# A change to a kernel

A Trainium2 kernel in raw Bass. Each change is traced through the code before it is run; then its result is given, and at the end why.

## The inputs

The reference program's inputs, by name, type and shape:

~~~text
x: float32 [2, 1024, 256]
ctx_1024: float32 [2, 77, 256]
mask_BxS2_bk0: bool [2, 77]
g_xattn: float32 [1]
g_ffn: float32 [1]
L0_xattn_W: float32 [256, 256]
L0_xattn_b: float32 [256]
L0_ffn_w_router: float32 [256, 8]
L0_ffn_fc1_w: float32 [8, 256, 512]
L0_ffn_fc2_w: float32 [8, 256, 256]
L0_ffn_gate_w: float32 [256, 512]
L0_ffn_up_w: float32 [256, 512]
L0_ffn_down_w: float32 [512, 256]
~~~

## The kernel

This version passes the check below. Parts that the changes do not touch are left out, as marked.

~~~python
import concourse.bass as bass
from concourse import mybir
from contextlib import ExitStack
F32 = mybir.dt.float32
F32R = mybir.dt.float32r
BF16 = mybir.dt.bfloat16
I32 = mybir.dt.int32
U8 = mybir.dt.uint8
ALU = mybir.AluOpType
ACT = mybir.ActivationFunctionType
X = mybir.AxisListType.X
P = 128
B, S, D = 2, 1024, 256
J = 77
E, I = 8, 256
F = 512
TOK = B * S
NT = TOK // P
TB = S // P
NG = 8
GT = NT // NG
GN = GT * P
K = D // P
FC = F // P
NS = 4
SN = TOK // NS
ST = SN // P
UNITS = NS * FC
REGION = TOK + P
PAD_ROW = E * REGION
ROW = D + 4
N_TILES = (2 * TOK + E * (P - 1)) // P
# ... lines 33 to 35 left out
SCH = 6
WCH = 3 * E
CHUNKS = SCH + WCH
SLOTS = 4
LOADS = 8
# ... lines 41 to 49 stand in the diff
    parts = nc.dram_tensor("parts", [2 * TOK, D], F32).ap()
    x_v = x.rearrange("b (p t) d -> b p t d", t=TB)
    out_v = out.rearrange("b (p t) d -> b p t d", t=TB)
    parts_v = parts.rearrange("(k b p t) d -> k b p t d", k=2, b=B, t=TB)
    with ExitStack() as ctx:
        here = [16640]
        def at_byte(name, shape, dt, byte):
            return nc.alloc_sbuf_tensor_at(name, shape, dt, offset=byte)
        def sb(name, shape, dt=F32):
            n = 1
            for d in shape[1:]:
                n *= d
            n *= 2 if dt is BF16 else 1 if dt is U8 else 4
            h = at_byte(name, shape, dt, here[0])
            here[0] += (n + 31) // 32 * 32
            return h
        def sem(name):
            return ctx.enter_context(nc.semaphore(name))
        ew_hi_at = here[0]
# ... lines 69 to 71 left out
        sw_at = here[0]
        sw_hi = sb("sw_hi", [P, SCH, 512], F32R)
        sw_lo = sb("sw_lo", [P, SCH, 512], F32R)
        acc = sb("acc", [P, NT, D])
        hrows_at = here[0]
        hrows = sb("hrows", [P, NT, ROW])
        ht_hi_at = here[0]
        ht_hi = sb("ht_hi", [P, K, TOK], F32R)
        ht_lo_at = here[0]
# ... lines 81 to 86 left out
        a1 = ew_hi_at + 12 * 2048
        xn = [at_byte(f"xn{i}", [P, GT, D], F32, a1 + 2048 * i) for i in range(2)]
        xt = [at_byte(f"xt{i}", [P, K, GN], F32, a1 + 4096 + 2048 * i) for i in range(2)]
        xp = [at_byte(f"xp{i}", [P, K, GN], F32, a1 + 8192 + 2048 * i) for i in range(2)]
        wt = at_byte("wt", [P, K, D], F32, a1 + 12288)
        y_sb_ = at_byte("y_ctx", [J, B, D], F32, a1 + 14336)
        yT = at_byte("yT", [P, K, B * J], F32, a1 + 16384)
        yp = at_byte("yp", [P, K, B * J], F32, a1 + 17664)
        a2 = a1 + 18944
        s_in = [at_byte(f"s_in{i}", [P, GT, J], F32, a2 + 640 * i) for i in range(2)]
        eT = [at_byte(f"eT{i}", [J, GN], F32, a2 + 1280 + 1024 * i) for i in range(2)]
        mbias = at_byte("mbias", [P, B, J], F32, a2 + 3328)
        mrow = at_byte("mrow", [P, B, J], U8, a2 + 3968)
        a3 = ew_hi_at + 8 * 2048
        lgx = at_byte("lgx", [P, HT, 2 * E], F32, a3)
        lg = at_byte("lg", [P, HT, E], F32, a3 + 512)
        qa = at_byte("qa", [P, HT, E], F32, a3 + 768)
        oh = at_byte("oh", [P, 2, HT, E], F32, a3 + 1024)
        place = at_byte("place", [P, HT, E], F32, a3 + 1536)
        q = at_byte("q", [P, 2, HT, E], F32, a3 + 1792)
        cmp9 = at_byte("cmp9", [P, N_TILES, E + 1], F32, a3 + 4096)
# ... lines 108 to 116 stand in the diff
        sm = sb("sm", [P, SMALL])
        bcol = sm[:, 2:2 + K]
        wr_raw = sm[:, 2 + K:].rearrange("p (k e) -> p k e", e=E)
# ... lines 120 to 123 left out
        st1 = sb("st1", [P, NT, 6])
        mv1 = sb("mv1", [P, NT, 2])
        nm1 = sb("nm1", [P, NT])
        ve1 = sb("ve1", [P, NT])
        rs1 = sb("rs1", [P, NT])
        st2 = sb("st2", [P, NT, 6])
        mv2 = sb("mv2", [P, NT, 2])
        nm2 = sb("nm2", [P, NT])
        ve2 = sb("ve2", [P, NT])
        rs2 = sb("rs2", [P, NT])
        nb2 = sb("nb2", [P, NT])
        s_max = sb("s_max", [P, NT])
        s_sum = sb("s_sum", [P, NT])
        s_inv = sb("s_inv", [P, NT])
        s_coef = sb("s_coef", [P, NT])
        pick = sb("pick", [P, NT, E], BF16)
        mx = sb("mx", [P, 2, NT])
        idx = sb("idx", [P, 2, NT])
        i_low = sb("i_low", [P, NT])
        low_first = sb("low_first", [P, NT])
        wsm = sb("wsm", [P, 4, NT])
        slotf = sb("slotf", [P, 2, HT])
        slot = sb("slot", [P, NH, 2, HT], I32)
        e_m8 = sb("e_m8", [P, E])
        e_reg = sb("e_reg", [P, E])
        tix = sb("tix", [P, N_TILES])
        e9 = sb("e9", [P, E + 1])
        down3 = sb("down3", [P, SLOTS])
        cnt = sb("cnt", [P, E])
        cnti = sb("cnti", [P, 3, E], I32)
        cum = sb("cum", [P, 5, E])
        turns_f = sb("turns_f", [P, 2, SLOTS])
        turns_i = sb("turns_i", [P, 2, SLOTS], I32)
# ... lines 157 to 162 stand in the diff
        dst = sb("dst", [P, N_TILES], I32)
        w_t = sb("w_t", [P, N_TILES])
        pad_rows = sb("pad_rows", [P, ROW])
# ... lines 166 to 172 stand in the diff
            xt_ps xt xp_ps xp sc_ps sc_in sc_max sc_exp eT_ps eT mt_ps s_inv coef resid stats2 mean2 pre2 pow2 rstd2 h_ready
# ... lines 174 to 180 stand in the diff
        chunk_in = [sem(f"chunk_in{i}") for i in range(CHUNKS // 2)]
        tile_in = [sem(f"tile_in{i}") for i in range(LOADS)]
        part_out = [sem(f"part_out{i}") for i in range(SLOTS)]
        low_in = [sem(f"low_in{g}") for g in range(NS)]
        high_in = [sem(f"high_in{g}") for g in range(NS)]
        def after(eng, name, value):
            if not (isinstance(value, int) and value <= 0):
                eng.wait_ge(s[name], value)
# ... lines 189 to 194 left out
        def batch_of(g):
            return g // (NG // B)
        def chunk_bufs(i):
            c = ORDER[i]
            raw_, hi_, lo_ = (sw_raw, sw_hi, sw_lo) if c < SCH else (ew_raw, ew_hi, ew_lo)
# ... lines 200 to 206 stand in the diff
            after(eng, "chunk_h", i + 1)
            raw_, hi_, lo_ = chunk_bufs(i)
            eng.tensor_tensor(out=lo_, in0=raw_, in1=hi_.bitcast(F32), op=ALU.subtract)\
                .then_inc(s["chunk_lp" if by_pool(i) else "chunk_lv"], 1)
        block = ctx.enter_context(nc.Block())
        @block.sync
        def _(sp):
            def load_x(g):
                b, t = g // (NG // B), GT * (g % (NG // B))
                sp.dma_start(acc[:, GT * g:GT * g + GT, :], x_v[b, :, t:t + GT, :]).then_inc(x_in[g], 16)
            load_x(0)
            sp.dma_start(sm[:], small).then_inc(small_in, 16)
            sp.dma_start(mrow[:], mask).then_inc(mask_in, 16)
            load_x(1)
            sp.wait_ge(x_in[0], 16)
            for g in range(2, NG):
                load_x(g)
            for i in range(0, CHUNKS, 2):
                c = ORDER[i]
                to = sw_raw[:, c:c + 2, :] if c < SCH else ew_raw[:, c - SCH:c - SCH + 2, :]
                sp.dma_start(to, chunks[c:c + 2].rearrange("c p n -> p c n")).then_inc(chunk_in[i // 2], 16)
            after(sp, "const_r", 6)
            sp.dma_start(rows[PAD_ROW:PAD_ROW + P, :], pad_rows[:]).then_inc(s["pads"], 16)
            after(sp, "tb", 2)
            for e in range(E):
                c = sp.value_load(cnti[0:1, 0, e:e + 1], min_val=0, max_val=TOK)
# ... lines 233 to 245 stand in the diff
                     for p in range(SLOTS)]
                for p in range(SLOTS):
                    sp.wait_ge(part_out[p], n[p])
                for g in range(NS):
                    b, t = g // (NS // B), ST * (g % (NS // B))
                    sp.dma_start(buf[:, ST * g:ST * g + ST, :], parts_v[part, b, :, t:t + ST, :])\
# ... lines 252 to 258 stand in the diff
            pool.memset(half[:], -0.5).then_inc(s["const_m"], 1)
            pool.wait_ge(s["const_i"], 1)
            pool.affine_select(out=ident[:], in_=ident[:], compare_op=ALU.not_equal, fill=1.0, base=0,
                               pattern=[[-1, P]], channel_multiplier=1).then_inc(s["const_i"], 1)
            pool.wait_ge(s["const_m"], 1)
            pre = {"1": 0, "2": 0}
            def rstd(which, sl, ve, mv, nm, rs):
                n = sl.stop - sl.start
                pool.tensor_scalar(ve[:, sl], mv[:, sl, 1], EPS, None, ALU.add).then_inc(s["pre" + which], 1)
                pool.tensor_scalar(nm[:, sl], mv[:, sl, 0], -1.0, None, ALU.mult).then_inc(s["pre" + which], 1)
# ... lines 269 to 274 left out
            def norm_first(g):
                after(pool, "rstd1", g + 1)
                after(pool, "xt_ps", g - 1)
                for j in range(GT):
                    i = GT * g + j
                    pool.tensor_scalar(xn[g % 2][:, j, :], acc[:, i, :], nm1[:, i:i + 1], rs1[:, i:i + 1],
                                       ALU.add, ALU.mult).then_inc(s["xn_ready"], 1)
            def rstd_second(g):
# ... lines 283 to 286 left out
                pool.tensor_tensor(out=nb2[:, sl], in0=nm2[:, sl], in1=rs2[:, sl], op=ALU.mult).then_inc(s["rstd2"], 1)
# ... lines 288 to 300 left out
            pool.iota(hrows[:, :, D].rearrange("p (b t) -> p b t", b=B), pattern=[[S, B], [1, TB]], base=0,
                      channel_multiplier=TB, allow_small_or_imprecise_dtypes=True).then_inc(s["const_r"], 1)
            pool.memset(pad_rows[:, 0:D], 0.0).then_inc(s["const_r"], 1)
            pool.memset(pad_rows[:, D:D + 1], NOWHERE).then_inc(s["const_r"], 1)
            pool.memset(pad_rows[:, D + 1:ROW], 0.0).then_inc(s["const_r"], 3)
            def weigh(h):
                sl = slice(HT * h, HT * h + HT)
# ... lines 308 to 313 left out
                pool.tensor_scalar(i_low[:, sl], low_first[:, sl], 0.0, float(E), ALU.min, ALU.add).then_inc(s["wts"], 1)
                pool.tensor_scalar(wsm[:, 0, sl], low_first[:, sl], 0.0, 2.0, ALU.is_lt, ALU.mult).then_inc(s["wts"], 1)
                pool.wait_ge(s["wts"], 6 * h + 4)
                pool.tensor_tensor(out=hrows[:, sl, D + 1], in0=i_low[:, sl], in1=idx[:, 1, sl], op=ALU.add)\
                    .then_inc(s["fields"], 1)
                pool.tensor_scalar(wsm[:, 0, sl], wsm[:, 0, sl], -1.0, None, ALU.add).then_inc(s["wts"], 1)
                pool.wait_ge(s["wts"], 6 * h + 5)
                pool.tensor_tensor(out=wsm[:, 2, sl], in0=wsm[:, 0, sl], in1=wsm[:, 1, sl], op=ALU.mult)\
                    .then_inc(s["wts"], 1)
            def weight_fields(h):
                sl = slice(HT * h, HT * h + HT)
                after(pool, "tg_half", 2)
                after(pool, "w_tanh", h + 1)
                pool.tensor_scalar(hrows[:, sl, D + 2], wsm[:, 3, sl], tgh[:, 0:1], tgh[:, 0:1], ALU.mult, ALU.add)\
# ... lines 328 to 341 stand in the diff
                        in_=hrows[:, HT * h + i, :], in_offset=None, bounds_check=PAD_ROW - 1, oob_is_err=False,
                    ).then_inc(s["scattered"], 16)
            done = 0
            for t in range(NG + 2):
# ... lines 346 to 350 left out
                    rstd_second(t - 2)
                for i in range(done, done + chunks_at(t)):
                    cut_lo(pool, i)
# ... lines 354 to 363 stand in the diff
                pool.indirect_dma_start(
                    out=parts, out_offset=bass.IndirectOffsetOnAxis(ap=dst[:, t:t + 1], axis=0),
                    in_=y_out[:, t % SLOTS, :], in_offset=None, bounds_check=2 * TOK - 1, oob_is_err=False,
                ).then_inc(part_out[t % SLOTS], 16)
        @block.scalar
        def _(a):
# ... lines 370 to 373 left out
                return a.activation(out_, in_, ACT.Identity).then_inc(s[name], 1)
            def cut_hi(i):
                a.wait_ge(chunk_in[i // 2], 16)
# ... lines 377 to 383 stand in the diff
            hi(wr[:, :, 0:E], wr_raw, "wr_h")
            def context_relu():
                after(a, "yp_ps", 1)
                for o in range(K):
                    a.activation(yp[:, o, :], bank[7][:, o * B * J:(o + 1) * B * J], ACT.Relu, bias=bcol[:, o:o + 1])\
                        .then_inc(s["yp_r"], 1)
            def copy_xt(g):
                after(a, "xt_ps", g + 1)
                after(a, "xp_ps", K * (g - 1))
                hi(xt[g % 2][:], bank[0][:], "xt")
# ... lines 394 to 418 left out
            def silu(n):
                after(a, "gate_ps", n + 1)
                after(a, "act_l", n - 1)
                a.activation(act[:, n % 2, :], GU[n % 2][0][:], ACT.Silu).then_inc(s["sil"], 1)
            def silu_hi(n):
                after(a, "prod", n + 1)
                after(a, "dn_ps", n - 1)
                hi(act_hi[:, n % 2, :], act[:, n % 2, :], "act_h")
            def weight_tanh(h):
                sl = slice(HT * h, HT * h + HT)
                after(a, "wts", 6 * (h + 1))
                a.activation(wsm[:, 3, sl], wsm[:, 2, sl], ACT.Tanh, scale=0.5).then_inc(s["w_tanh"], 1)
            done = 0
            for t in range(NG):
# ... lines 433 to 444 left out
                for i in range(done, done + chunks_at(t)):
                    cut_hi(i)
                done += chunks_at(t)
            norm_second(NG - 3)
            turn_h(NG - 3)
# ... lines 450 to 456 stand in the diff
            silu_hi(0)
            cut_hi(IN_A - 1)
            norm_second(NG - 1)
            weight_tanh(0)
            silu(2)
            silu_hi(1)
# ... lines 463 to 476 stand in the diff
                hi(m_xt_hi[:, p, :], M_X[p][:, 0:D], "xT_h")
            def m_silu(t, p):
                after(a, "h1_ps", t + 1)
                after(a, "aT_ps", t - 1)
                a.activation(act[:, p, 0:I], M_H[p][:, 0:I], ACT.Silu).then_inc(s["m_sil"], 1)
            def m_a(t, p):
                after(a, "aT_ps", t + 1)
                after(a, "y2_ps", t - 1)
                hi(act_hi[:, p, 0:I], M_A[p][:, 0:I], "aT_h")
            def m_y(t, p):
                after(a, "y2_ps", t + 1)
                after(a, "w_f", t + 1)
                if t >= SLOTS:
# ... lines 490 to 505 stand in the diff
                m_silu(t, t % 2)
                m_a(t - 1, 1 - t % 2)
                if t + 2 < N_TILES:
                    m_x(t + 2, t % 2)
                m_y(t - 2, t % 2)
# ... lines 511 to 520 stand in the diff
            def lo(out_, in_, hi_, name):
                return TT(out_, in_, hi_.bitcast(F32), ALU.subtract).then_inc(s[name], 1)
            def stats_first(g):
                v.wait_ge(x_in[g], 16)
                for j in range(GT):
                    v.bn_stats(st1[:, GT * g + j, :], acc[:, GT * g + j, :]).then_inc(s["stats1"], 1)
                v.wait_ge(s["stats1"], GT * g + GT)
                for j in range(GT):
                    ins = v.bn_aggr(mv1[:, GT * g + j, :], st1[:, GT * g + j, :])
                ins.then_inc(s["mean1"], 1)
            def softmax_in(g):
                after(v, "sc_ps", g + 1)
                after(v, "eT_ps", g - 1)
                TT(s_in[g % 2][:], bank[2][:, 0:GT * J].rearrange("p (t j) -> p t j", t=GT),
                   bc_mid(mbias[:, batch_of(g), :], GT), ALU.add).then_inc(s["sc_in"], 1)
# ... lines 536 to 538 left out
            def softmax_out(g):
# ... lines 540 to 543 left out
                TS(s_coef[:, sl], s_inv[:, sl], tg[:, 0:1], None, ALU.mult).then_inc(s["coef"], 1)
            def residual(g):
                after(v, "mt_ps", g + 1)
                after(v, "coef", g + 1)
                for j in range(GT):
                    i = GT * g + j
                    STT(out=acc[:, i, :], in0=bank[4][:, j * D:j * D + D], scalar=s_coef[:, i:i + 1], in1=acc[:, i, :],
                        op0=ALU.mult, op1=ALU.add).then_inc(s["resid"], 1)
            def stats_second(g):
                for j in range(GT):
                    after(v, "resid", GT * g + j + 1)
                    v.bn_stats(st2[:, GT * g + j, :], acc[:, GT * g + j, :]).then_inc(s["stats2"], 1)
                after(v, "stats2", GT * g + GT)
                for j in range(GT):
                    ins = v.bn_aggr(mv2[:, GT * g + j, :], st2[:, GT * g + j, :])
                ins.then_inc(s["mean2"], 1)
            def turn_h(g):
                after(v, "ht_h", g + 1)
                sl = slice(g * GN, (g + 1) * GN)
                lo(ht_lo[:, :, sl], bank[5][:].rearrange("p (k n) -> p k n", k=K), ht_hi[:, :, sl], "ht_l")
            def product(n):
                after(v, "sil", n + 1)
                after(v, "up_ps", n + 1)
                TT(act[:, n % 2, :], act[:, n % 2, :], GU[n % 2][1][:], ALU.mult).then_inc(s["prod"], 1)
            def product_lo(n):
                after(v, "act_h", n + 1)
# ... lines 570 to 578 stand in the diff
            stats_first(1)
            v.wait_ge(mask_in, 16)
            TS(mbias[:], mrow[:], -BIG, None, ALU.mult).then_inc(s["mask_b"], 1)
# ... lines 582 to 584 left out
            TS(tgh[:, 0:1], tg[:, 1:2], 0.5, None, ALU.mult).then_inc(s["tg_half"], 1)
            TS(tgh[:, 1:2], tg[:, 1:2], -1.0 / TOK, None, ALU.mult).then_inc(s["tg_half"], 1)
            n = {"rt": 0, "tb": 0}
            def then(ins, name="rt"):
                ins.then_inc(s[name], 1)
                n[name] += 1
                v.wait_ge(s[name], n[name])
            def read_logits(h):
                after(v, "lg_ps", (NG // NH) * (h + 1))
                lp = bank[6][:, HT * h * 2 * E:HT * (h + 1) * 2 * E].rearrange("p (t e) -> p t e", e=2 * E)
                v.tensor_copy(lgx[:], lp).then_inc(s["lg_read"], 1)
            def top(h, k):
                sl = slice(HT * h, HT * h + HT)
                then(v.tensor_reduce(mx[:, k, sl], lg[:], X, ALU.max))
                then(TT(qa[:], lg[:], bc_last(mx[:, k, sl], E), ALU.is_equal))
                then(TT(qa[:], qa[:], bc_mid(e_m8[:], HT), ALU.mult))
                then(v.tensor_reduce(idx[:, k, sl], qa[:], X, ALU.min))
                then(TT(oh[:, k], bc_mid(e_m8[:], HT), bc_last(idx[:, k, sl], E), ALU.is_equal))
            def first_choice(h):
                after(v, "lg_read", h + 1)
                then(TT(lg[:], lgx[:, :, 0:E], lgx[:, :, E:2 * E], ALU.add))
                top(h, 0)
            def second_choice(h):
                sl = slice(HT * h, HT * h + HT)
                then(STT(out=lg[:], in0=oh[:, 0], scalar=-BIG, in1=lg[:], op0=ALU.mult, op1=ALU.add))
                top(h, 1)
                TT(pick[:, sl, :], oh[:, 0], oh[:, 1], ALU.add).then_inc(s["picked"], 1)
            def slots(h, ps):
                after(v, "rank_ps", h + 1)
                rk = ps[:, 0:HT * E].rearrange("p (t e) -> p t e", e=E)
                TT(place[:], rk, bc_mid(e_reg[:], HT), ALU.add).then_inc(s["placed"], 1)
                after(v, "placed", h + 1)
                then(TT(q[:].rearrange("p k t e -> p k (t e)"), oh[:].rearrange("p k t e -> p k (t e)"),
                        bc_mid(place[:].rearrange("p t e -> p (t e)"), 2), ALU.mult))
# ... lines 619 to 626 stand in the diff
                    residual(t - 2)
                    stats_second(t - 2)
                if 0 <= t - 1:
# ... lines 630 to 651 left out
            product(0)
            product_lo(0)
            slots(0, bank[7])
            product(1)
            product_lo(1)
            turn_h(NG - 1)
            product(2)
            product_lo(2)
            read_logits(1)
            first_choice(1)
# ... lines 662 to 675 stand in the diff
            then(TS(cnti[:, 1, :], cnt[:], float(P - 1), None, ALU.add), "tb")
            then(TS(cnti[:, 2, :], cnti[:, 1, :], 7, None, ALU.arith_shift_right), "tb")
            then(v.tensor_copy(cum[:, 0, :], cnti[:, 2, :]), "tb")
            product(6)
            for i, d in enumerate((1, 2, 4)):
                v.tensor_copy(cum[:, i + 1, 0:d], cum[:, i, 0:d]).then_inc(s["tb"], 1)
                n["tb"] += 1
                then(TT(cum[:, i + 1, d:E], cum[:, i, d:E], cum[:, i, 0:E - d], ALU.add), "tb")
            for k in range(2):
                TS(turns_f[:, k, :], down3[:], cum[:, 3, E - 2 + k:E - 1 + k], None, ALU.add).then_inc(s["tb"], 1)
            n["tb"] += 2
            product_lo(6)
            cut_later(6)
            v.wait_ge(s["tb"], n["tb"])
            then(v.tensor_copy(turns_i[:], turns_f[:]), "tb")
            TS(turns_n[:], turns_i[:], 2, 4, ALU.arith_shift_right, ALU.logical_shift_left).then_inc(s["tiles_known"], 1)
# ... lines 692 to 697 stand in the diff
            v.memset(cmp9b[:, :, E], float(PAD_ROW)).then_inc(s["tb"], 1)
            n["tb"] += 1
            then(STT(out=cmp9b[:, :, 0:E], in0=bc_last(tix[:], E), scalar=float(P), in1=bc_mid(cum[:, 2, :], N_TILES),
                     op0=ALU.mult, op1=ALU.add), "tb")
            product_lo(7)
            cut_later(7)
            then(TT(cmp9[:], bc_mid(e9[:], N_TILES), bc_last(t_exp[:], E + 1), ALU.is_equal), "tb")
# ... lines 705 to 716 stand in the diff
            def m_dst(t):
                i = t % LOADS
                v.wait_ge(tile_in[i], 16 * (t // LOADS + 1))
                TS(dst_tmp[:, t:t + 1], hrows[:, i, D + 1:D + 2], t_exp[:, t:t + 1], float(TOK),
                   ALU.not_equal, ALU.mult).then_inc(s["dst_t"], 1)
                after(v, "dst_t", t + 1)
                TT(dst[:, t:t + 1], dst_tmp[:, t:t + 1], hrows[:, i, D:D + 1], ALU.add).then_inc(s["dst_f"], 1)
                STT(out=w_t[:, t:t + 1], in0=dst_tmp[:, t:t + 1], scalar=hrows[:, i, D + 3:D + 4],
                    in1=hrows[:, i, D + 2:D + 3], op0=ALU.mult, op1=ALU.add).then_inc(s["w_f"], 1)
            def m_prod(t, p):
                after(v, "m_sil", t + 1)
                TT(act[:, p, 0:I], act[:, p, 0:I], M_H[p][:, I:2 * I], ALU.mult).then_inc(s["m_prod"], 1)
# ... lines 729 to 745 stand in the diff
            for t in range(2, N_TILES):
                m_prod(t, t % 2)
                m_a(t - 1, 1 - t % 2)
                if t + 2 < N_TILES:
# ... lines 750 to 765 stand in the diff
            full_ = slice(None)
            def mm3(ps, lhs, rhs, n, first=True, last=True, lone=True):
                i, total, ins = 0, 3 * n, None
                for k in range(n):
                    (lh, ll), (rh, rl) = lhs(k), rhs(k)
                    for a, b in ((lh, rh), (lh, rl), (ll, rh)):
                        ins = pe.matmul(ps, a, b, start=first and i == 0, stop=last and i == total - 1,
# ... lines 773 to 778 stand in the diff
                for k in range(K):
# ... lines 780 to 786 stand in the diff
                for k in range(K):
                    for j in range(GT):
                        ins = pe.transpose(bank[0][:, k * GN + j * P:k * GN + j * P + P],
                                           xn[g % 2][:, j, k * P:(k + 1) * P], ident[:])
                ins.then_inc(s["xt_ps"], 1)
            def project(g):
                after(pe, "xt", g + 1)
                after(pe, "xp", K * g)
                for o in range(K):
                    for k in range(K):
                        ins = pe.matmul(BP[o][:, 0:GN], wt[:, k, o * P:o * P + P], xt[g % 2][:, k, :],
                                        start=k == 0, stop=k == K - 1)
                    ins.then_inc(s["xp_ps"], 1)
            def scores(g):
# ... lines 801 to 803 left out
                for j in range(GT):
                    for k in range(K):
                        ins = pe.matmul(bank[2][:, j * J:(j + 1) * J], xp[g % 2][:, k, j * P:j * P + P],
                                        yp[:, k, b * J:(b + 1) * J], start=k == 0, stop=k == K - 1)
                ins.then_inc(s["sc_ps"], 1)
            def turn_e(g):
                after(pe, "sc_exp", GT * (g + 1))
                after(pe, "eT", g)
                for j in range(GT):
                    ins = pe.transpose(bank[3][0:J, j * P:(j + 1) * P], s_in[g % 2][:, j, :], ident[:])
                ins.then_inc(s["eT_ps"], 1)
            def matched(g):
# ... lines 816 to 818 left out
                for j in range(GT):
                    ins = pe.matmul(bank[4][:, j * D:j * D + D], eT[g % 2][:, j * P:j * P + P], y_sb_[:, b, :],
                                    start=True, stop=True)
                ins.then_inc(s["mt_ps"], 1)
            def turn_h(g):
                after(pe, "h_ready", GT * (g + 1))
                after(pe, "ht_l", g)
                for k in range(K):
                    for j in range(GT):
                        ins = pe.transpose(bank[5][:, k * GN + j * P:k * GN + j * P + P],
                                           hrows[:, GT * g + j, k * P:(k + 1) * P], ident[:])
                ins.then_inc(s["hT_ps"], 1)
            def router(g):
                after(pe, "ht_l", g + 1)
                for j in range(GT):
                    i = GT * g + j
                    at_ = i * 2 * E
                    for k in range(K):
                        pe.matmul(bank[6][:, at_:at_ + 2 * E], ht_hi[:, k, i * P:(i + 1) * P], wr[:, k, :],
                                  start=k == 0, stop=False, skip_group_check=True)
                        ins = pe.matmul(bank[6][:, at_:at_ + E], ht_lo[:, k, i * P:(i + 1) * P], wr[:, k, 0:E],
                                        start=False, stop=k == K - 1, skip_group_check=True)
                ins.then_inc(s["lg_ps"], 1)
            def rank(h, ps):
                after(pe, "picked", h + 1)
                last = h == NH - 1
                here_ = HT * h
                pe.matmul(ps[:, 0:HT * E], before[:], pick[:, here_:here_ + HT, :].rearrange("p t e -> p (t e)"),
                          start=True, stop=False, skip_group_check=True)
                for j in range(here_ + HT if last else HT - 1):
                    t0 = max(0, j + 1 - here_)
                    t1 = HT + 1 if last else HT
                    ins = pe.matmul(ps[:, t0 * E:t1 * E].rearrange("p (t e) -> p t e", e=E), ones[:],
                                    bc_mid(pick[:, j, :], t1 - t0), start=False, stop=t1 == t0 + 1,
                                    skip_group_check=True)
                ins.then_inc(s["rank_ps"], 1)
            def gate_up(n):
                g, f = n // FC, n % FC
                after(pe, "ht_l", (SN // GN) * (g + 1))
                after(pe, "chunk_lp", 4)
                after(pe, "prod", n - 1)
                for ps, c, name in ((GU[n % 2][0], 0, "gate_ps"), (GU[n % 2][1], 2, "up_ps")):
                    mm3(ps[:], lambda k: both(sw_hi, sw_lo, full_, c + k, slice(f * P, f * P + P)),
                        lambda k: both(ht_hi, ht_lo, full_, k, slice(g * SN, (g + 1) * SN)), K).then_inc(s[name], 1)
            def down(n):
# ... lines 864 to 879 stand in the diff
                    pe.wait_ge(y_in, 16)
                if t == 4:
# ... lines 882 to 898 left out
            gate_up(0)
# ... lines 900 to 906 left out
            gate_up(1)
            after(pe, "const_c", 2)
            rank(0, bank[7])
            router(NG - 2)
            gate_up(2)
            turn_h(NG - 1)
            after(pe, "resid", NT)
# ... lines 914 to 920 stand in the diff
                    rank(1, bank[5])
            def m_turn_x(t, p):
# ... lines 923 to 925 left out
                for k in range(K):
                    ins = pe.transpose(M_X[p][:, k * P:(k + 1) * P], hrows[:, i, k * P:(k + 1) * P], ident[:])
                ins.then_inc(s["xT_ps"], 1)
            def expert_of(t):
                return nc.values_load(t_w[0:1, bass.ds(t, 1)], engines=(mybir.EngineType.PE,), min_val=0,
                                      max_val=E - 1, skip_runtime_bounds_check_because="t_w is held to 0..E-1")
            def weights(e, c, lo_, hi_):
                return tuple(at(w, 3 * e + c)[:, lo_:hi_] for w in (ew_hi, ew_lo))
# ... lines 934 to 939 stand in the diff
                after(pe, "m_prod", t + 1)
                after(pe, "aT_l", t - 1)
                for k in range(K):
                    ins = pe.transpose(M_A[p][:, k * P:(k + 1) * P], act[:, p, k * P:(k + 1) * P], ident[:])
                ins.then_inc(s["aT_ps"], 1)
            def m_down(t, p, e):
                after(pe, "aT_l", t + 1)
                after(pe, "y_sb", t - 1)
                mm3(M_Y[p][:, 0:D], lambda k: both(act_hi, act_lo, full_, p, slice(k * P, k * P + P)),
# ... lines 949 to 975 stand in the diff
                if t + 2 < N_TILES:
                    m_turn_x(t + 2, p)
                m_down(t - 2, p, e[t - 2])
                if t + 1 < N_TILES:
                    e.append(expert_of(t + 1))
                    m_up(t + 1, 1 - p, e[t + 1])
# ... lines 982 to 987 stand in the diff
    from concourse import mybir as _mybir
    from concourse.bass_utils import run_bass_kernel_spmd as _run
    get = lambda name: _np.ascontiguousarray(inputs[name])
    nc = _bacc.Bacc("TRN2", target_bir_lowering=False, num_devices=1)
    ctx = get("ctx_1024")
    by_part = lambda a: a.reshape(a.shape[0] // P, P, -1).transpose(1, 0, 2)
    small = _np.concatenate([
        _np.broadcast_to(get("g_xattn").reshape(1, 1), (P, 1)), _np.broadcast_to(get("g_ffn").reshape(1, 1), (P, 1)),
        get("L0_xattn_b").reshape(K, P).T, by_part(get("L0_ffn_w_router")).reshape(P, K * E)], axis=1)
    up = lambda a: a.reshape(-1, P, 512)
    down = lambda a: a.reshape(-1, 2, P, D).transpose(0, 2, 1, 3).reshape(-1, P, 512)
    fc1, fc2 = get("L0_ffn_fc1_w"), get("L0_ffn_fc2_w")
    ew = _np.concatenate([fc1.reshape(E, K, P, 512), down(fc2).reshape(E, 1, P, 512)], axis=1).reshape(WCH, P, 512)
    arrays = {
        "x": get("x"),
        "ctx_t": by_part(ctx.transpose(2, 0, 1).reshape(D, B * J)),
        "ctx": ctx.transpose(1, 0, 2),
        "mask": _np.broadcast_to(get("mask_BxS2_bk0")[None], (P, B, J)),
        "small": small,
        "W_t": by_part(get("L0_xattn_W").T),
        "chunks": _np.concatenate([up(get("L0_ffn_gate_w")), up(get("L0_ffn_up_w")), down(get("L0_ffn_down_w")), ew]),
# ... lines 1009 to 1016 left out
~~~

## The check

Each version is built for the chip and then run in the instruction-level simulator with its race detector on. The run must end, and the outputs must be finite and agree with the reference within bounds. A version can fail by a data race, a semaphore race, a deadlock, NaN or inf, wrong values, a read of memory that it has not written, or a refusal by the build. The simulator fills memory that was never written with NaN and refuses most reads of bytes that still belong to an earlier tile. The race detector takes semaphore waits and drains, with what follows from them, as order. Queue order serves between TensorE's matmuls and transposes, except in the row-tile case below; on another engine it does not order a compute instruction's write after an earlier compute instruction's read, whatever the distance. It also counts as data races, when nothing orders them, two engines on one PSUM bank and 32-partition quadrant, reads included; two matmuls from different row tiles of one tiling mode into one bank and quadrant; and two Pool instructions in which different Q7 cores both read or both write the same 16 partitions, the cores being counted from each operand's start partition. A wait on an engine's compute instruction covers its earlier compute instructions. Most reads of SBUF or PSUM bytes last written under another tensor's name are refused, padding included.

## Change 1, to the kernel above

~~~diff
--- before.py
+++ after.py
@@ -41,9 +41,12 @@
 SMALL = 2 + K + K * E
 NH = 2
 HT = NT // NH
-IN_A = 9
-BY_POOL = 11
-LATER = {5: 1, 6: 2, 7: 1, 8: 2, 9: 1, 10: 3, 11: 3, 12: 2, 13: 1, 14: 3}
+IN_A = 8
+HELD = FC
+U0 = UNITS - HELD
+LATE_E = 3
+LATE = range(SCH + 3 * (E - LATE_E) - 4, CHUNKS - 4)
+LATER = {3: 1, 4: 1, 5: 2, 6: 1, 7: 1, 8: 2, 9: 2, 10: 3}
 ORDER = list(range(SCH + 8)) + list(range(SCH + 12, CHUNKS)) + list(range(SCH + 8, SCH + 12))
 def build(nc, x, ctx_t, ctx_in, mask, small, W_t, chunks, out):
     rows = nc.dram_tensor("rows", [PAD_ROW + P, ROW], F32).ap()
@@ -108,9 +111,9 @@
         cmp9b = at_byte("cmp9b", [P, N_TILES, E + 1], F32, a3 + 4096 + 1408)
         m_xt_hi = at_byte("m_xt_hi", [P, 2, D], F32R, ht_hi_at)
         m_xt_lo = at_byte("m_xt_lo", [P, 2, D], F32R, ht_hi_at + 2048)
-        y_out = at_byte("y_out", [P, SLOTS, D], F32, ht_hi_at + 4096)
-        low_buf = at_byte("low_buf", [P, NT, D], F32, sw_at)
-        high_buf = at_byte("high_buf", [P, NT, D], F32, ht_lo_at)
+        y_out = at_byte("y_out", [P, SLOTS, D], F32, ht_hi_at + 8192)
+        low_buf = at_byte("low_buf", [P, NT, D], F32, ew_hi_at)
+        high_buf = at_byte("high_buf", [P, NT, D], F32, ew_hi_at + 16384)
         ident = sb("ident", [P, P])
         ones = sb("ones", [P, P], BF16)
         before = sb("before", [P, P], BF16)
@@ -157,6 +160,8 @@
         turns_n = sb("turns_n", [P, 2, SLOTS], I32)
         t_exp = sb("t_exp", [P, N_TILES])
         t_w = sb("t_w", [P, N_TILES], I32)
+        t_needf = sb("t_needf", [P, N_TILES])
+        t_need = sb("t_need", [P, N_TILES], I32)
         t_off = sb("t_off", [P, N_TILES], I32)
         t_offf = sb("t_offf", [P, N_TILES])
         dst_tmp = sb("dst_tmp", [P, N_TILES])
@@ -166,7 +171,7 @@
         assert here[0] <= 229376, here[0]
         bank = [ctx.enter_context(nc.psum_tensor(f"bank{i}", [P, 512], F32)) for i in range(8)]
         GU = ((bank[0], bank[1]), (bank[2], bank[3]))
-        BD = ((bank[4], bank[7]), (bank[4], bank[7]), (bank[5], bank[6]), (bank[4], bank[7]))
+        BD = ((bank[4], bank[7]), (bank[5], bank[6]), (bank[4], bank[7]), (bank[4], bank[7]))
         BP = (bank[1], bank[7])
         M_H, M_Y, M_A, M_X = (bank[0], bank[1]), (bank[4], bank[7]), (bank[2], bank[3]), (bank[5], bank[6])
         names = """const_i const_c const_r const_m stats1 mean1 pre1 rstd1 xn_ready yp_ps yp_r tanh_g tg_half mask_b wr_h wr_l
@@ -174,7 +179,7 @@
             hT_ps ht_h ht_l lg_ps lg_read rt picked rank_ps placed wts w_sign w_tanh fields slots scattered pads tb tiles_known
             chunk_h chunk_lp chunk_lv gate_ps up_ps sil prod act_h act_l dn_ps dn_added
             xT_ps xT_h xT_l h1_ps m_sil m_prod aT_ps aT_h aT_l y2_ps y_sb dst_t dst_f w_f
-            low_added done outs""".split()
+            low_added done last_ps outs""".split()
         s = {n: sem(n) for n in names}
         x_in = [sem(f"x_in{g}") for g in range(NG)]
         small_in, wt_in, yT_in, y_in, mask_in = (sem(n) for n in ("small_in", "wt_in", "yT_in", "y_in", "mask_in"))
@@ -200,7 +205,7 @@
             c = c if c < SCH else c - SCH
             return raw_[:, c, :], hi_[:, c, :], lo_[:, c, :]
         def by_pool(i):
-            return i < BY_POOL
+            return i < IN_A or i in LATE
         def chunks_at(slot_):
             return 1 if 1 <= slot_ <= IN_A else 0
         def cut_lo(eng, i):
@@ -233,13 +238,12 @@
                 sp.dma_start(rows[bass.ds(c + e * REGION, P), :], pad_rows[:]).then_inc(s["pads"], 16)
             after(sp, "pads", 16 * (E + 1))
             after(sp, "scattered", 16 * 2 * NT)
-            after(sp, "tiles_known", 3)
+            after(sp, "tiles_known", 4)
             for t in range(N_TILES):
                 after(sp, "xT_ps", t - LOADS + 1)
                 after(sp, "w_f", t - LOADS + 1)
                 off = sp.value_load(t_off[0:1, t:t + 1], min_val=0, max_val=PAD_ROW)
                 sp.dma_start(hrows[:, t % LOADS, :], rows[bass.ds(off, P), :]).then_inc(tile_in[t % LOADS], 16)
-            after(sp, "dn_ps", UNITS)
             for part, landed, buf in ((0, low_in, low_buf), (1, high_in, high_buf)):
                 least = (TOK if part == 0 else 2 * TOK) // P // SLOTS
                 n = [sp.value_load(turns_n[0:1, part, p:p + 1], min_val=16 * least, max_val=16 * N_TILES)
@@ -252,7 +256,9 @@
                         .then_inc(landed[g], 16)
             for p in range(SLOTS):
                 sp.wait_ge(part_out[p], 16 * ((N_TILES + SLOTS - 1 - p) // SLOTS))
-            after(sp, "outs", 16 * NS)
+            after(sp, "dn_added", TOK // P)
+            sp.dma_start(out_v[B - 1, :, TB - 2:TB, :], acc[:, NT - 2:NT, :]).then_inc(s["outs"], 16)
+            after(sp, "outs", 16 * (NS + 1))
         @block.gpsimd
         def _(pool):
             pool.memset(ident[:], 0.0).then_inc(s["const_i"], 1)
@@ -328,14 +334,12 @@
                     .then_inc(s["fields"], 1)
                 pool.tensor_scalar(hrows[:, sl, D + 3], wsm[:, 3, sl], tgh[:, 1:2], None, ALU.mult)\
                     .then_inc(s["fields"], 1)
-            def scatter(h):
+            def scatter(h, n0, n1):
                 after(pool, "h_ready", HT * (h + 1))
                 after(pool, "fields", 3 * (h + 1))
                 after(pool, "const_r", 6)
                 after(pool, "slots", h + 1)
-                for n in range(2 * HT):
-                    if h == 0 and n in (5, 12):
-                        cut_lo(pool, IN_A + (n > 5))
+                for n in range(n0, n1):
                     k, i = n % 2, n // 2
                     pool.indirect_dma_start(
                         out=rows, out_offset=bass.IndirectOffsetOnAxis(ap=slot[:, h, k, i:i + 1], axis=0),
@@ -354,10 +358,13 @@
                 done += chunks_at(t)
             weigh(0)
             weight_fields(0)
-            scatter(0)
+            scatter(0, 0, HT)
             weigh(1)
+            scatter(0, HT, 2 * HT)
             weight_fields(1)
-            scatter(1)
+            scatter(1, 0, 2 * HT)
+            for i in LATE:
+                cut_lo(pool, i)
             for t in range(N_TILES):
                 after(pool, "dst_f", t + 1)
                 after(pool, "y_sb", t + 1)
@@ -377,7 +384,7 @@
                 if i == IN_A:
                     after(a, "mt_ps", NG)
                 if i == CHUNKS - 4:
-                    after(a, "tiles_known", 3)
+                    after(a, "tiles_known", 4)
                 hi(chunk_bufs(i)[1], chunk_bufs(i)[0], "chunk_h")
             a.wait_ge(small_in, 16)
             a.activation(tg[:], sm[:, 0:2], ACT.Tanh).then_inc(s["tanh_g"], 1)
@@ -450,7 +457,6 @@
             softmax_exp(NG - 1)
             silu(0)
             copy_eT(NG - 1)
-            cut_hi(IN_A - 2)
             norm_second(NG - 2)
             turn_h(NG - 2)
             silu(1)
@@ -463,14 +469,14 @@
             turn_h(NG - 1)
             silu_hi(2)
             i = IN_A
-            for n in range(3, UNITS - 1):
+            for n in range(3, U0 - 1):
                 silu(n)
-                for i in range(i, min(i + 2, CHUNKS)):
+                if n == 5:
+                    weight_tanh(1)
+                for i in range(i, min(i + 3, CHUNKS)):
                     cut_hi(i)
                 i = min(i + 1, CHUNKS)
                 silu_hi(n)
-                if n == 6:
-                    weight_tanh(1)
             def m_x(t, p):
                 after(a, "xT_ps", t + 1)
                 after(a, "h1_ps", t - 1)
@@ -490,16 +496,16 @@
                     a.wait_ge(part_out[t % SLOTS], 16 * (t // SLOTS))
                 a.activation(y_out[:, t % SLOTS, :], M_Y[p][:, 0:D], ACT.Identity, scale=w_t[:, t:t + 1])\
                     .then_inc(s["y_sb"], 1)
-            silu(UNITS - 1)
+            silu(U0 - 1)
             m_x(0, 0)
             m_x(1, 1)
-            silu_hi(UNITS - 1)
-            after(a, "act_l", UNITS - 1)
+            silu_hi(U0 - 1)
+            after(a, "act_l", U0 - 1)
             m_silu(0, 0)
-            after(a, "act_l", UNITS)
+            after(a, "act_l", U0)
             m_silu(1, 1)
             m_x(2, 0)
-            after(a, "dn_ps", UNITS)
+            after(a, "dn_ps", U0)
             m_a(0, 0)
             m_x(3, 1)
             for t in range(2, N_TILES):
@@ -511,10 +517,25 @@
             m_a(N_TILES - 1, (N_TILES - 1) % 2)
             for t in (N_TILES - 2, N_TILES - 1):
                 m_y(t, t % 2)
-            for g in range(NS):
+            def send(g):
                 after(a, "done", g + 1)
                 b, t = g // (NS // B), ST * (g % (NS // B))
                 a.dma_start(out_v[b, :, t:t + ST, :], acc[:, ST * g:ST * g + ST, :]).then_inc(s["outs"], 16)
+            after(a, "aT_ps", N_TILES)
+            after(a, "y2_ps", N_TILES)
+            silu(U0)
+            silu_hi(U0)
+            silu(U0 + 1)
+            silu_hi(U0 + 1)
+            silu(U0 + 2)
+            send(0)
+            silu_hi(U0 + 2)
+            silu(U0 + 3)
+            send(1)
+            silu_hi(U0 + 3)
+            send(2)
+            after(a, "dn_added", TOK // P - 2)
+            a.dma_start(out_v[B - 1, :, TB - ST:TB - 2, :], acc[:, NT - ST:NT - 2, :]).then_inc(s["outs"], 16)
         @block.vector
         def _(v):
             TT, TS, STT = v.tensor_tensor, v.tensor_scalar, v.scalar_tensor_tensor
@@ -570,9 +591,11 @@
                 after(v, "dn_ps", n - 1)
                 lo(act_lo[:, n % 2, :], act[:, n % 2, :], act_hi[:, n % 2, :], "act_l")
             def add_down(g):
-                after(v, "dn_ps", FC * g + FC)
+                after(v, "dn_ps", FC * g + FC if g < NS - 1 else 0)
                 for j in range(ST):
                     i = ST * g + j
+                    if g == NS - 1:
+                        after(v, "last_ps", j + 1)
                     STT(out=acc[:, i, :], in0=BD[g][j // 2][:, (j % 2) * D:(j % 2) * D + D], scalar=tg[:, 1:2],
                         in1=acc[:, i, :], op0=ALU.mult, op1=ALU.add).then_inc(s["dn_added"], 1)
             stats_first(0)
@@ -619,8 +642,9 @@
                 then(v.tensor_reduce(slotf[:], q[:], X, ALU.add))
                 v.tensor_copy(slot[:, h], slotf[:]).then_inc(s["slots"], 1)
             def cut_later(u):
-                first = BY_POOL + sum(m for w, m in LATER.items() if w < u)
-                for i in range(first, first + LATER.get(u, 0)):
+                mine = [i for i in range(CHUNKS) if not by_pool(i)]
+                first = sum(m for w, m in LATER.items() if w < u)
+                for i in mine[first:first + LATER.get(u, 0)]:
                     cut_lo(v, i)
             for t in range(NG):
                 if 0 <= t - 2:
@@ -662,14 +686,16 @@
             product(3)
             second_choice(1)
             product_lo(3)
+            cut_later(3)
             product(4)
+            cut_later(4)
             product_lo(4)
             product(5)
-            add_down(0)
             slots(1, bank[5])
             v.tensor_copy(cnt[:], bank[5][:, HT * E:(HT + 1) * E]).then_inc(s["tb"], 1)
+            add_down(0)
+            cut_later(5)
             product_lo(5)
-            cut_later(5)
             n["tb"] = 1
             v.wait_ge(s["tb"], 1)
             then(v.tensor_copy(cnti[:, 0, :], cnt[:]), "tb")
@@ -692,6 +718,8 @@
             then(TT(cmp9[:, :, 0:E], bc_mid(cum[:, 3, :], N_TILES), bc_last(tix[:], E), ALU.is_le), "tb")
             then(v.tensor_reduce(t_exp[:], cmp9[:, :, 0:E], X, ALU.add), "tb")
             TS(t_w[:], t_exp[:], float(E - 1), None, ALU.min).then_inc(s["tiles_known"], 1)
+            then(TS(t_needf[:], t_exp[:], 3.0, IN_A - 3.0 * (E - 1 - LATE_E), ALU.mult, ALU.add), "tb")
+            TS(t_need[:], t_needf[:], float(IN_A), float(IN_A + len(LATE)), ALU.max, ALU.min).then_inc(s["tiles_known"], 1)
             then(TT(cum[:, 4, :], cum[:, 3, :], cum[:, 0, :], ALU.subtract), "tb")
             product(7)
             then(STT(out=cum[:, 2, :], in0=cum[:, 4, :], scalar=-float(P), in1=e_reg[:], op0=ALU.mult, op1=ALU.add), "tb")
@@ -705,12 +733,12 @@
             then(TT(cmp9b[:], cmp9b[:], cmp9[:], ALU.mult), "tb")
             then(v.tensor_reduce(t_offf[:], cmp9b[:], X, ALU.add), "tb")
             v.tensor_copy(t_off[:], t_offf[:]).then_inc(s["tiles_known"], 1)
-            for u in range(8, UNITS - 1):
+            for u in range(8, U0 - 1):
                 product(u)
                 if u % FC == 1:
                     add_down(u // FC - 1)
+                cut_later(u)
                 product_lo(u)
-                cut_later(u)
             def m_x(t, p):
                 after(v, "xT_h", t + 1)
                 lo(m_xt_lo[:, p, :], M_X[p][:, 0:D], m_xt_hi[:, p, :], "xT_l")
@@ -729,17 +757,17 @@
             def m_a(t, p):
                 after(v, "aT_h", t + 1)
                 lo(act_lo[:, p, 0:I], M_A[p][:, 0:I], act_hi[:, p, 0:I], "aT_l")
-            product(UNITS - 1)
+            product(U0 - 1)
             m_x(0, 0)
             m_x(1, 1)
-            product_lo(UNITS - 1)
+            product_lo(U0 - 1)
             m_dst(0)
             m_prod(0, 0)
             m_dst(1)
             m_prod(1, 1)
             m_x(2, 0)
             m_a(0, 0)
-            add_down(NS - 1)
+            add_down(NS - 2)
             m_x(3, 1)
             m_dst(2)
             m_dst(3)
@@ -750,16 +778,34 @@
                     m_x(t + 2, t % 2)
                     m_dst(t + 2)
             m_a(N_TILES - 1, (N_TILES - 1) % 2)
-            after(v, "dn_added", ST * NS)
-            for g in range(NS):
+            def add_low(g):
                 sl = slice(ST * g, ST * g + ST)
                 v.wait_ge(low_in[g], 16)
+                after(v, "dn_added", ST * min(g + 1, NS - 1))
                 TT(acc[:, sl, :], acc[:, sl, :], low_buf[:, sl, :], ALU.add).then_inc(s["low_added"], 1)
-            for g in range(NS):
+            def add_high(g):
                 sl = slice(ST * g, ST * g + ST)
                 v.wait_ge(high_in[g], 16)
                 after(v, "low_added", g + 1)
                 TT(acc[:, sl, :], acc[:, sl, :], high_buf[:, sl, :], ALU.add).then_inc(s["done"], 1)
+            add_low(0)
+            add_low(1)
+            product(U0)
+            product_lo(U0)
+            add_low(2)
+            product(U0 + 1)
+            product_lo(U0 + 1)
+            add_low(3)
+            add_high(0)
+            add_high(1)
+            product(U0 + 2)
+            product_lo(U0 + 2)
+            add_high(2)
+            product(U0 + 3)
+            product_lo(U0 + 3)
+            add_high(3)
+            after(v, "done", NS)
+            add_down(NS - 1)
         @block.tensor
         def _(pe):
             both = lambda h, l, *ix: (h[ix], l[ix])
@@ -773,6 +819,9 @@
                                         skip_group_check=not lone)
                         i += 1
                 return ins
+            after(pe, "const_i", 2)
+            for _ in range(14):
+                pe.matmul(bank[2][:, 0:P], ident[:], ident[:], start=True, stop=True)
             pe.wait_ge(wt_in, 16)
             pe.wait_ge(yT_in, 16)
             for o in range(K):
@@ -780,7 +829,6 @@
                     ins = pe.matmul(bank[7][:, o * B * J:(o + 1) * B * J], wt[:, k, o * P:o * P + P], yT[:, k, :],
                                     start=k == 0, stop=k == K - 1)
             ins.then_inc(s["yp_ps"], 1)
-            after(pe, "const_i", 2)
             def turn_x(g):
                 after(pe, "xn_ready", GT * (g + 1))
                 after(pe, "xt", g)
@@ -864,16 +912,21 @@
                 g, f = n // FC, n % FC
                 after(pe, "chunk_lp", SCH)
                 after(pe, "act_l", n + 1)
-                if f == 0 and g == 2:
+                if f == 0 and g == 1:
                     after(pe, "tb", 1)
-                elif f == 0:
-                    after(pe, "dn_added", ST * min(g, 2))
+                elif f == 0 and g == 2:
+                    after(pe, "dn_added", ST)
+                elif f == 0 and g == 3:
+                    after(pe, "y_sb", N_TILES)
                 for j in range(ST):
                     ins = mm3(BD[g][j // 2][:, (j % 2) * D:(j % 2) * D + D],
                               lambda k: both(act_hi, act_lo, full_, n % 2, slice(j * P, j * P + P)),
                               lambda k: both(sw_hi, sw_lo, full_, 4 + f // 2, slice((f % 2) * D, (f % 2) * D + D)),
                               1, first=f == 0 and j % 2 == 0, last=f == FC - 1, lone=False)
-                ins.then_inc(s["dn_ps"], 1)
+                    if n == UNITS - 1:
+                        ins.then_inc(s["last_ps"], 1)
+                if n < UNITS - 1:
+                    ins.then_inc(s["dn_ps"], 1)
             for t in range(NG):
                 turn_x(t)
                 if t == 1:
@@ -914,7 +967,7 @@
             after(pe, "placed", 1)
             down(0)
             router(NG - 1)
-            for n in range(3, UNITS - 1):
+            for n in range(3, U0 - 1):
                 gate_up(n)
                 down(n - 2)
                 if n == 5:
@@ -934,6 +987,11 @@
             def m_up(t, p, e):
                 after(pe, "xT_l", t + 1)
                 after(pe, "m_prod", t - 1)
+                if t < 4:
+                    need = pe.value_load(t_need[0:1, t:t + 1], min_val=IN_A, max_val=IN_A + len(LATE))
+                    after(pe, "chunk_lp", need)
+                elif t == 4:
+                    after(pe, "chunk_lp", IN_A + len(LATE))
                 mm3(M_H[p][:], lambda k: both(m_xt_hi, m_xt_lo, full_, p, slice(k * P, k * P + P)),
                     lambda k: weights(e, k, 0, 512), K).then_inc(s["h1_ps"], 1)
             def m_turn_a(t, p):
@@ -949,27 +1007,26 @@
                     lambda k: weights(e, 2, k * D, k * D + D), K).then_inc(s["y2_ps"], 1)
             after(pe, "slots", NH)
             after(pe, "tb", 1)
-            gate_up(UNITS - 1)
-            after(pe, "dn_added", ST * 3)
+            gate_up(U0 - 1)
+            after(pe, "dn_added", ST * 2)
             m_turn_x(0, 0)
             m_turn_x(1, 1)
-            down(UNITS - 3)
-            after(pe, "chunk_lp", BY_POOL)
-            after(pe, "chunk_lv", CHUNKS - BY_POOL)
-            after(pe, "prod", UNITS - 1)
-            after(pe, "tiles_known", 3)
+            down(U0 - 3)
+            after(pe, "chunk_lv", CHUNKS - IN_A - len(LATE))
+            after(pe, "prod", U0 - 1)
+            after(pe, "tiles_known", 4)
             e = [expert_of(0)]
             m_up(0, 0, e[0])
-            down(UNITS - 2)
+            down(U0 - 2)
             e.append(expert_of(1))
             m_up(1, 1, e[1])
-            down(UNITS - 1)
+            down(U0 - 1)
             m_turn_x(2, 0)
             m_turn_a(0, 0)
             m_turn_x(3, 1)
             e.append(expert_of(2))
             m_up(2, 0, e[2])
-            after(pe, "dn_added", ST * NS)
+            after(pe, "dn_added", ST * 3)
             for t in range(2, N_TILES):
                 p = t % 2
                 m_turn_a(t - 1, 1 - p)
@@ -982,6 +1039,16 @@
             m_turn_a(N_TILES - 1, (N_TILES - 1) % 2)
             for t in (N_TILES - 2, N_TILES - 1):
                 m_down(t, t % 2, e[t])
+            after(pe, "m_prod", N_TILES)
+            gate_up(U0)
+            after(pe, "aT_l", N_TILES)
+            gate_up(U0 + 1)
+            down(U0)
+            gate_up(U0 + 2)
+            gate_up(U0 + 3)
+            down(U0 + 1)
+            down(U0 + 2)
+            down(U0 + 3)
 def kernel(**inputs):
     import numpy as _np
     import concourse.bacc as _bacc
~~~

### Trace

1. The hunks in order:
 - Constants: IN_A 8, HELD 4, U0 12, LATE range(17, 26), a new LATER.
 - `y_out` moves to ht_hi_at+8192; `low_buf` and `high_buf` move into the ew_hi bytes.
 - New `t_needf`, `t_need`; BD[1] and BD[2] are swapped; new semaphore `last_ps`.
 - by_pool changes; sync waits tiles_known 4, drops the dn_ps wait and sends a last output piece.
 - Pool splits the scatter and cuts the LATE chunks.
 - Scalar takes three chunks per unit; units 12..15 run after the expert tiles.
 - Vector: add_down(3) waits `last_ps` per j, cut_later is reindexed, t_need is computed, adds and held units are interleaved.
 - Tensor: 14 warm-up matmuls, new waits in `down` and `m_up`, four held units at the end.

2. Are the chunk counts complete? Pool has 0..7 and 17..25, which is 17. Vector has 8..16 and 26..29, which is 13, and LATER sums to 1+1+2+1+1+2+2+3 = 13. PE waits chunk_lv `CHUNKS - IN_A - len(LATE)` = 13. Scalar cuts 0..6 in its loop over t, 7 by `cut_hi(IN_A - 1)`, then 8-10 at n=3, 11-13 at n=4, and so on to 26-28 at n=9 and 29 at n=10. All 30 are covered.

3. Can a cut wait on a later one? cut_later(9) needs positions 16 and 26; 26 is cut by Scalar at n=9, before silu_hi(9). cut_later(10) needs 29, cut at n=10 before silu_hi(10). The wait for tiles_known 4 at position 26 is met by Vector before its u=8 trip: turns_n, t_w, t_need and t_off make four. No cycle is visible.

4. Does t_need protect the weights? Positions 17..25 hold ORDER entries 21..29, which are expert chunks 15..23, experts 5..7. t_need is 3e-4 clamped to 8..17: expert 4 gives 8, expert 5 gives 11, expert 7 gives 17. Pool increments chunk_lp in order, so 11 means chunks 15..17 are cut. At t=4 the wait is 17. PE waits tiles_known 4 before loading t_need. This closes.

5. Do the moved buffers hit live data?
 - `y_out` covers bytes 8192..12288 of ht_hi, which is k=1, tokens 0..1023. Held units read tokens 1536..2047, at 6144..8192 and 14336..16384; m_xt takes 0..4096. All are disjoint.
 - `low_buf` covers chunks 0..7, experts 0 to 2, and is loaded after every tile through expert 6 has been sent out.
 - `high_buf` covers chunks 8..15, experts 2 to 5, loaded after all real tiles; padding tiles use expert 7, chunks 21..23. Pool's own cut of chunk 15 precedes, through PE's wait at t=4, the part_out values that sync awaits.

6. Are the swapped BD banks free? down(4) writes banks 5 and 6 after tb 1, which follows Vector's read of bank 5 in slots(1) and the cnt copy; bank 6 was read by read_logits(1) earlier on Vector, and that wait covers it. down(8) writes 4 and 7 after dn_added 4. m_turn_x(0) uses bank 5 after dn_added 8, so add_down(1) has read 5 and 6. m_down waits dn_added 12. These close.

7. Held units, starting accesses. gate_up(12) uses banks 0 and 1 after m_prod 39, the last reader of M_H. gate_up(13) uses 2 and 3 after aT_l 39, the last M_A reader. down(12) uses 4 and 7 after y_sb 39. Scalar's silu(12) writes act after aT_ps 39, and act_hi is rewritten after y2_ps 39. gate_up(14) has prod 13, and gate_up(15) has prod 14. Each reuse has a wait.

8. Can the end deadlock? Scalar's send(0) needs done 1, and add_high(0) precedes product(14) on Vector; send(1) needs done 2, also earlier. product_lo(15) needs act_h 16, which comes after send(1). silu_hi(15) needs dn_ps 14, which is down(13). Nothing awaits dn_ps 16 now. The outs total is three sends, Scalar's split piece and sync's piece, 16*5, as awaited.

9. Is the new per-j handover of down(15) safe? The writer is:
 `ins = mm3(BD[g][j // 2][:, (j % 2) * D:(j % 2) * D + D], ...`
 `if n == UNITS - 1: ins.then_inc(s["last_ps"], 1)`
 With g=3, BD[3] is (bank 4, bank 7). j=0 writes bank 4 columns 0..255, j=1 bank 4 columns 256..511, j=2 bank 7 columns 0..255, j=3 bank 7 columns 256..511.
 The reader is add_down(3): `after(v, "last_ps", j + 1)`, then an STT reading the same slice. For j=0 it requires last_ps 1 only, so it may read bank 4 while PE's three matmuls for j=1 write bank 4, on all 128 partitions. For j=2, last_ps 3 leaves j=3's writes to bank 7 open in the same way.

10. Does another wait order that pair? Before add_down(3) Vector waits `done` 4, its own counter, and act_h 16 in product_lo(15). Neither follows down(15). PE's down(15) waits act_l 16, which precedes the read, but nothing on PE between j=0 and j=1 waits on Vector: `dn_added` is not awaited in this unit (f=3). So the read of j=0 and the write of j=1 have no order in either direction. The first semaphore step covers only the j=0 matmuls and earlier ones. The columns are disjoint, but the Trainium skill's PSUM page says that disjoint columns of one bank and quadrant still collide, and that the guard must be by bank × quadrant. The old form waited dn_ps 16, after all four j, so the exposure is new.

11. Remaining places. The warm-up matmuls write bank 2 after const_i 2, long before the scores on the same queue, and nobody reads them. The output pieces are acc rows 12..13 after dn_added 14 and rows 14..15 after 16, both behind `done` 4 on Vector. The added SBUF is two 39-element tiles, about 320 bytes; the total cannot be formed from the printed lines.

12. Weighing: counts, waits and aliases elsewhere close on printed lines. The pair in step 9 is unordered on every schedule, since the order is missing rather than merely tight, and the check counts two engines on one bank and quadrant as a data race. The values themselves would likely be right, so the forecast is a reported PSUM bank conflict between Vector's add_down(3) and PE's down(15).

Verdict before the run: it fails with a data race (chance of passing: 6 in 100).

### Result

The version failed with a data race.

~~~text
PsumBankConflict: PSUM bank conflict (core 0): DVE READ(bank4) and the earlier PE WRITE(bank4) both use PSUM bank 4, partitions 0-31, and nothing orders them: the earlier instruction is PE instruction #1269 and engine DVE is only synchronized with PE instructions through #1266.
Prior Instruction I-6696 :  PE Matmult out=[dt.float32@bank4_set+256:[[512, 128], [1, 256]]] in=[dt.float32r@sw_hi_51_set+2816:[[3072, 128], [1, 256]], dt.float32r@act_lo_59_set+640:[[1024, 128], [1, 128]]] start_tensor_calc=False stop_tensor_calc=True tile_size=(128, 128) tile_position=(0, 0)  update:S[last_ps]++1
Current Instruction I-3273 : DVE TensorScalarPtr wait:S[last_ps]>=1 out=[dt.float32@acc_53_set+3072:[[4096, 128], [1, 256]]] in=[dt.float32@bank4_set:[[512, 128], [1, 256]], dt.float32@tg_96_set+1:[[2, 128], [1, 1]], dt.float32@acc_53_set+3072:[[4096, 128], [1, 256]]] op0=AluOpType.mult reverse0=False op1=AluOpType.add reverse1=False apply_transpose=False is_tensor_scalar_addr=False is_scalar_tensor_tensor=True is_tensor_tensor_scan=False negate_second_output=False  update:S[dn_added]++1
~~~

## Trying a fix

Step 9 found this fault: DVE's I-3273 in `add_down(3)` reads bank 4 on `last_ps` 1 while PE's I-6696, the j=1 matmul, writes column 256 onward. The handover must come once per bank, after j=1 and j=3, which mends bank 7 too.

~~~diff
--- before.py
+++ after.py
@@ -596,5 +596,5 @@
                     i = ST * g + j
                     if g == NS - 1:
-                        after(v, "last_ps", j + 1)
+                        after(v, "last_ps", j // 2 * 2 + 2)
                     STT(out=acc[:, i, :], in0=BD[g][j // 2][:, (j % 2) * D:(j % 2) * D + D], scalar=tg[:, 1:2],
                         in1=acc[:, i, :], op0=ALU.mult, op1=ALU.add).then_inc(s["dn_added"], 1)
~~~

The waits become 2, 2, 4, 4, so Vector reads bank 4 only after both of its column halves are written, and bank 7 likewise. While PE writes bank 7, Vector may read bank 4, which is a different bank. PE increments `last_ps` four times and waits on nothing of Vector between them, so no deadlock arises. The output pieces still see `dn_added` 14 and 16. A later hidden fault is the remaining, small risk. Chance of passing: 92 in 100.

The patched version passed the check.

The run confirms that the waits 2, 2, 4, 4 close the conflict and that no second fault shows in the check; the patched version was not run on a chip. The patch cures the fault. It gives up reading j = 0 during j = 1's writes, and j = 2 during j = 3's, but keeps the overlap of bank 4's reads with bank 7's writes. Bank 7 is mended by the same line; no run tested it alone.

## Why change 1 failed

The check and the PSUM page guard by bank and quadrant, so disjoint columns do not help. Before the change, one wait for `dn_ps` 16, after all four j, protected these lines. A run on a chip can be harmed: the page measured a TensorE write against a VectorE read raising `PSUM_COLLISION` (1004) with mostly wrong read data; this kernel on a chip is not run.

The trace in hindsight. The forecast of a failure was right. Steps 9 and 10 decided it, and they hold. Step 12's "values themselves would likely be right" is a guess, since on a chip the PSUM page reports mostly wrong colliding reads.

To carry over. When a wait on a finished accumulation is split into per-piece counts, check for each read that the other engine's writes to the same PSUM bank and quadrant are ordered before or after it, by its count or by another wait, since disjoint columns still conflict.
